# A change to a kernel

A Trainium2 kernel in raw Bass. Each change is traced through the code before it is run; then its result is given, and at the end why.

## The inputs

The reference program's inputs, by name, type and shape:

~~~text
L0_attn_a_x: float32 [1, 2048, 128]
L0_attn_a_W_qkv: float32 [128, 384]
L0_attn_a_q_scale: float32 [128]
L0_attn_a_k_scale: float32 [128]
L0_attn_a_W_out: float32 [128, 128]
L0_attn_b_key_w: float32 [128, 128]
L0_attn_b_key_b: float32 [128]
L0_attn_b_vq_w: float32 [256, 128]
L0_attn_b_out_w: float32 [128, 128]
L0_attn_b_out_b: float32 [128]
L0_ffn_W_r: float32 [128, 128]
L0_ffn_W_k: float32 [128, 128]
L0_ffn_W_v: float32 [128, 128]
L0_ffn_mu_r: float32 [128]
L0_ffn_mu_k: float32 [128]
L1_attn_a_Wq: float32 [128, 128]
L1_attn_a_Wk: float32 [128, 128]
L1_attn_a_Wv: float32 [128, 128]
L1_attn_a_Wo: float32 [128, 128]
L1_attn_a_gn_w: float32 [128]
L1_attn_a_gn_b: float32 [128]
L1_attn_b_Wq: float32 [128, 128]
L1_attn_b_Wk: float32 [128, 128]
L1_attn_b_Wv: float32 [128, 128]
L1_attn_b_Wo: float32 [128, 128]
L1_attn_b_gamma: float32 [128]
L1_attn_b_beta: float32 [128]
L1_attn_b_Wg1: float32 [128, 8]
L1_attn_b_Wg2: float32 [8, 128]
L1_ffn_gate_w: float32 [128, 8]
L1_ffn_w1: float32 [8, 128, 512]
L1_ffn_w2: float32 [8, 512, 128]
L1_ffn_w3: float32 [8, 128, 512]
~~~

## The kernel

This version passes the check below. Parts that the changes do not touch are left out, as marked.

~~~python
import concourse.bass as bass
from concourse import mybir
from contextlib import ExitStack
FP32 = mybir.dt.float32
BF16 = mybir.dt.bfloat16
U32 = mybir.dt.uint32
ACT = mybir.ActivationFunctionType
ALU = mybir.AluOpType
AX = mybir.AxisListType
T = 2048
D = 128
H = 16
HD = D // H
P = 128
NT = T // P
# ... lines 16 to 18 left out
E = 8
F = 512
NF = F // P
TOP = 2
ST = TOP * NT + E - 1
# ... lines 24 to 31 left out
C_IDENT = 0
# ... lines 33 to 37 left out
C_QMASK = C_RANK + E
# ... lines 39 to 42 left out
WEIGHTS = [("qkv", 3 * D), ("wout", D), ("wr", D), ("wk", D), ("wv", D), ("hk", D), ("hv", D), ("hq", D), ("ho", D),
           ("rq", D), ("rk", D), ("rv", D), ("ro", D), ("lq", D), ("lk", D), ("lv", D), ("lo", D), ("lg1", HD),
           ("gate", E)]
VECTORS = ["q_scale", "k_scale", "key_b", "mu_r", "mu_k", "gn_w", "gn_b", "gamma", "beta"]
LOADS = 1 + len(WEIGHTS) + len(VECTORS)
def build(nc, io):
    ctx = ExitStack()
    with ctx:
        def sb(name, shape, dt=FP32):
            return ctx.enter_context(nc.sbuf_tensor(name, shape, dt))
        stage_sems = []
        def sem(name):
            stage_sems.append(nc.alloc_semaphore(name=name))
            return stage_sems[-1]
# ... lines 57 to 75 left out
        w1 = sb("w1", [P, E, F])
        w3 = sb("w3", [P, E, F])
        w2 = sb("w2", [P, E, NF, D])
# ... lines 79 to 81 left out
        arena = sb("arena", [P, 24 * 1024 + 8])
        ps = ctx.enter_context(nc.psum_tensor("ps", [P, 8, CH], FP32))
        ident = cst[:, C_IDENT:C_IDENT + P]
        pick = cst[:, C_PICK:C_PICK + HD * P].rearrange("p (e m) -> p e m", e=HD)
        head_mean = cst[:, C_HEAD:C_HEAD + P]
        rank = cst[:, C_RANK:C_RANK + E]
# ... lines 88 to 92 left out
        slots = [nc.dram_tensor(f"slots{i}", [ST * P, ROW], FP32, kind="Internal").ap() for i in range(2)]
        results = [nc.dram_tensor(f"results{i}", [(TOP * NT + ST) * P, D], FP32, kind="Internal").ap() for i in range(2)]
        slots_cleared = ctx.enter_context(nc.semaphore("slots_cleared"))
        EMPTY1 = E * F // ROW
        empty = [(0, EMPTY1, w2[:].rearrange("p e f d -> p (e f d)")[:, 0:EMPTY1 * ROW].rearrange("p (s c) -> p s c", c=ROW)),
                 (EMPTY1, ST, arena[:, 11 * NT * D:11 * NT * D + (ST - EMPTY1) * ROW].rearrange("p (s c) -> p s c", c=ROW))]
        loaded = ctx.enter_context(nc.semaphore("loaded"))
        moe_loaded = ctx.enter_context(nc.semaphore("moe_loaded"))
# ... lines 101 to 107 left out
        class Norm:
# ... lines 109 to 116 left out
            def vector(self, dve, after=lambda g: None):
# ... lines 118 to 125 left out
                nc.vector.tensor_tensor(sq, diff, diff, ALU.mult)
                nc.vector.tensor_scalar(mean, mean, 0.5, None, ALU.mult)
                link(nc.vector.tensor_scalar(m2, m2, 1.0 / D, self.eps, ALU.mult, ALU.add))
                nc.vector.scalar_tensor_tensor(out=var, in0=sq, scalar=0.25, in1=m2, op0=ALU.mult,
                                               op1=ALU.add).then_inc(self.var_ready, 1)
                for g in range(n // 4):
                    dve.wait_ge(self.rstd_ready, g + 1)
                    for t in range(4 * g, 4 * g + 4):
                        ins = nc.vector.tensor_scalar(self.dst[:, t, :], self.src[:, t, :], small[:, 0, t:t + 1],
                                                      small[:, 5, t:t + 1], ALU.subtract, ALU.mult)
# ... lines 136 to 142 left out
            def tensor(self, pe, groups=None):
                for g in groups or range(self.n // 4):
# ... lines 145 to 147 left out
                    for i in range(4):
                        ins = nc.tensor.transpose(ps[:, self.banks[g % 2], i * P:(i + 1) * P],
                                                  self.dst[:, 4 * g + i, :], ident)
                    ins.then_inc(self.turned, 1)
            def scalar(self, act, groups=None):
                for g in groups or range(self.n // 4):
                    act.wait_ge(self.turned, g + 1)
                    nc.scalar.copy(xT[:, g * CH:(g + 1) * CH], ps[:, self.banks[g % 2], :]).then_inc(self.out, 1)
# ... lines 156 to 216 left out
        def softmax_attention():
# ... lines 218 to 229 left out
            with ExitStack() as mem:
                def own(name, shape, dt=FP32):
                    return mem.enter_context(nc.sbuf_tensor(name, shape, dt))
                spare = w1[:].rearrange("p e f -> p (e f)")
# ... lines 234 to 236 left out
                vg = w3[:].rearrange("p e f -> p (e f)").rearrange("p (b t j m) -> p b t j m", b=2, t=NT, j=GH)
# ... lines 238 to 251 left out
                with nc.Block() as block:
                    @block.vector
                    def _(dve):
                        norm.vector(dve)
                        dve.wait_ge(tables_loaded, 32)
                        nc.vector.tensor_copy(identb, ident)
                        nc.vector.tensor_copy(cstb[:, P:3 * P], cst[:, C_QMASK:C_QMASK + 2 * P])
                        dve.wait_ge(empty_zeroed, len(empty))
                        for a, b, dst in empty:
                            nc.vector.tensor_scalar(dst[:, :, D].bitcast(U32), count[:, TOP * NT + a:TOP * NT + b], float(P), row_number,
                                                    ALU.mult, ALU.add).then_inc(empty_ready, 1)
# ... lines 263 to 269 left out
                        nc.vector.tensor_scalar(qscaled[:], col["q_scale"], float(HD) ** -0.5, None, ALU.mult).then_inc(scaled, 1)
# ... lines 271 to 301 left out
                    def _(act):
                        norm.scalar(act)
                        for t in range(NT):
                            act.wait_ge(projected, t + 1)
                            nc.scalar.copy(qk.rearrange("p (s t) d -> p s t d", s=2)[:, :, t, :],
# ... lines 307 to 327 left out
                with nc.Block() as block:
# ... lines 329 to 361 left out
                    def _(act):
                        act.wait_ge(scaled, 1)
                        def take_mid(g):
                            s, o = g // NC, slice(g % NC * CH, (g % NC + 1) * CH)
                            act.wait_ge(rest_ready, g + 1)
                            nc.scalar.copy(parts[:, s, 1, o], rest[:, s, o]).then_inc(mid, 1)
                        for g in range(2 * NC):
# ... lines 369 to 373 left out
                            nc.scalar.copy(parts[:, s, 0, o], feat[:, s, o]).then_inc(high, 1)
# ... lines 375 to 424 left out
                ST, S, O = 0, 4, 7
                DEPTH = 3
                with nc.Fori(0, 2) as i:
                    with nc.Block() as block:
# ... lines 429 to 456 left out
                        def keep_values(dve, k):
# ... lines 458 to 463 left out
                            for t in range(TPC):
                                ins = nc.vector.tensor_tensor(
                                    ctxt[:, c * TPC + t, bass.ds(i * (2 * GH * HD) + b * GH * HD, GH * HD)].rearrange("p (j d) -> p j d", j=GH),
                                    o[:, t, :, 0:HD],
                                    rec[:, k % 2, t].rearrange("p (j a) -> p j a", a=1).to_broadcast([P, GH, HD]), ALU.mult)
# ... lines 469 to 505 left out
                        def _(pe):
# ... lines 507 to 527 left out
                            def scores(u, j):
# ... lines 529 to 535 left out
                                ins = nc.tensor.matmul(ps[:, ST + j, off:CH], Ks[b][:, j, kt * P:(kt + 1) * P],
                                                       Qs[b][:, j, c * CH + off:(c + 1) * CH], start=True, stop=not diagonal)
                                if diagonal:
                                    ins = nc.tensor.matmul(ps[:, ST + j, off:off + P], identb, kmask, start=False, stop=True)
# ... lines 540 to 551 left out
                            for what, n, *j in PLAN:
# ... lines 553 to 563 left out
                                if what == "turn values":
                                    pe.wait_ge(o_out, n + 1)
                                    m = free_bank(what, n)
                                    for t in range(TPC):
                                        ins = nc.tensor.transpose(ps[:, S + m % DEPTH, t * P:(t + 1) * P],
                                                                  osb[:, n % 2, t * P:(t + 1) * P], ident)
                                    ins.then_inc(ring_ready, 1)
                        @block.scalar
                        def _(act):
                            for what, n, *j in PLAN:
                                if what == "scores":
# ... lines 575 to 578 left out
                                    nc.scalar.activation(probs[:, n % 2, j[0], off:CH], ps[:, ST + j[0], off:CH],
                                                         ACT.Exp).then_inc(exp_done, 1)
                                if what == "values":
                                    k = UNIT[n][0]
                                    if n + 1 == u0[k + 1]:
# ... lines 584 to 586 left out
                                        nc.scalar.copy(osb[:, k % 2, :], ps[:, O, :]).then_inc(o_out, 1)
# ... lines 588 to 593 left out
        def project_out(name, src, weight, source_norm):
            turned = sem(name + "_turned")
            copied = sem(name + "_copied")
            product = sem(name + "_product")
            added = sem(name + "_added")
            with nc.Block() as block:
                @block.sync
                def _(sp):
                    sp.dma_start(w1[:], io["w1"].rearrange("e h f -> h e f")).then_inc(moe_loaded, 16)
                    sp.dma_start(w3[:], io["w3"].rearrange("e h f -> h e f")).then_inc(moe_loaded, 16)
                    sp.dma_start(w2[:], io["w2"].rearrange("e (t f) h -> f e t h", f=P)).then_inc(moe_loaded, 16)
                @block.tensor
                def _(pe):
                    def turn(g):
                        if g >= 2:
                            pe.wait_ge(copied, g - 1)
                        for t in range(TPC):
                            ins = nc.tensor.transpose(ps[:, g % 2, t * P:(t + 1) * P], src[:, g * TPC + t, :], ident)
# ... lines 612 to 614 left out
                    for g in range(NC):
                        pe.wait_ge(copied, g + 1)
# ... lines 617 to 625 left out
                def _(act):
                    for g in range(NC):
                        act.wait_ge(turned, g + 1)
                        nc.scalar.copy(xT[:, g * CH:(g + 1) * CH], ps[:, g % 2, :]).then_inc(copied, 1)
# ... lines 630 to 637 left out
        def channel_mix(name):
# ... lines 639 to 656 left out
            with nc.Block() as block:
                @block.vector
                def _(dve):
                    norm.vector(dve)
                    for c in range(NC):
                        o = slice(c * CH, (c + 1) * CH)
                        dve.wait_ge(differed, c + 1)
                        nc.vector.scalar_tensor_tensor(out=xk[:, o], in0=diff[:, o], scalar=col["mu_k"], in1=xt[:, o],
                                                       op0=ALU.mult, op1=ALU.add)
                        nc.vector.scalar_tensor_tensor(out=xr[:, o], in0=diff[:, o], scalar=col["mu_r"], in1=xt[:, o],
                                                       op0=ALU.mult, op1=ALU.add).then_inc(mixed_r, 1)
                    for c in range(NC):
# ... lines 669 to 672 left out
                        nc.vector.tensor_tensor(rv[:, o], ps[:, 6 + c % 2, :], r[:, o], ALU.mult).then_inc(gated, 1)
# ... lines 674 to 721 left out
        def linear_attention(name, kind):
            wq, wk, wv = {"gated": ("hq", "hk", "hv"), "retention": ("rq", "rk", "rv"), "lightning": ("lq", "lk", "lv")}[kind]
            at = [0]
            def take(words):
                at[0] += words
                return arena[:, at[0] - words:at[0]]
            q = take(2 * CH).rearrange("p (b t) -> p b t", b=2)
            k = take(2 * CH).rearrange("p (b t) -> p b t", b=2)
            dec = take(2 * CH).rearrange("p (b t) -> p b t", b=2)
            vs = take(2 * CH).rearrange("p (b t) -> p b t", b=2)
            upd = take(2 * CH).rearrange("p (b t) -> p b t", b=2)
            SB, ZB = HD + 4, HD
            LAG = 4
            state = take(SB * CH).rearrange("p (b t) -> p b t", b=SB)
            z = take(ZB * CH).rearrange("p (b t) -> p b t", b=ZB)
            vrep = take(HD * P).rearrange("p (e h d) -> p e h d", e=HD, h=H)
            orep = take(HD * P).rearrange("p (e m) -> p e m", e=HD)
            y = take(T)
            gate = take(T)
            g1 = take(2 * CH)[0:HD, :].rearrange("p (b t) -> p b t", b=2)
            negb = take(1)
            VB = 4
            vd = take(VB * CH).rearrange("p (b t) -> p b t", b=VB)
# ... lines 745 to 774 left out
            with nc.Block() as block:
                @block.gpsimd
                def _(pool):
                    norm.gpsimd(pool)
                    wvT = w[wv][:].rearrange("p (h e) -> p h e", e=HD)
                    if kind == "gated":
                        nc.gpsimd.tensor_scalar(negb, col["key_b"], -1.0, None, ALU.mult).then_inc(negb_ready, 1)
                    for e in range(HD):
                        nc.gpsimd.tensor_copy(vrep[:, e], wvT[:, :, e:e + 1].to_broadcast([P, H, HD])).then_inc(rep_ready, 1)
                    for n in range(NC * HD):
# ... lines 785 to 789 left out
                        nc.gpsimd.tensor_tensor(z[:, n % ZB, :], state[:, n % SB, :], q[:, c % 2, :], ALU.mult).then_inc(z_ready, 1)
# ... lines 791 to 805 left out
                def _(dve):
                    norm.vector(dve)
                    def update(n):
# ... lines 809 to 823 left out
                        nc.vector.tensor_tensor(upd[:, n % 2, :], v_in, k[:, n // HD % 2, :], ALU.mult).then_inc(upd_ready, 1)
                    update(0)
                    for n in range(NC * HD):
# ... lines 827 to 836 left out
                        nc.vector.tensor_tensor_scan(
                            out=state[:, n % SB, :], data0=a, data1=upd[:, n % 2, :],
                            initial=0.0 if c == 0 else state[:, (n - HD) % SB, CH - 1:CH],
                            op0=ALU.mult, op1=ALU.add).then_inc(scanned, 1)
# ... lines 841 to 849 left out
                def copy_out(act, c):
                    act.wait_ge(z_used, (c + 1) * HD)
                    nc.scalar.copy(y[:, c * CH:(c + 1) * CH], ps[:, 6 + c % 2, :]).then_inc(sum_out, 1)
                @block.scalar
                def _(act):
                    def take_kq(c):
# ... lines 856 to 864 left out
                        elif kind == "retention":
                            nc.scalar.copy(k[:, c % 2, :], pk).then_inc(kq_out, 1)
                        else:
                            nc.scalar.activation(k[:, c % 2, :], pk, ACT.Silu).then_inc(kq_out, 1)
                        act.wait_ge(kq_ready, 2 * c + 2)
                        pq = ps[:, 3, :]
                        if kind == "gated":
                            nc.scalar.copy(q[:, c % 2, :], pq).then_inc(kq_out, 1)
                        elif kind == "retention":
                            nc.scalar.mul(q[:, c % 2, :], pq, float(HD) ** -0.5).then_inc(kq_out, 1)
                        else:
                            nc.scalar.activation(q[:, c % 2, :], pq, ACT.Silu).then_inc(kq_out, 1)
# ... lines 877 to 879 left out
                    for n in range(NC * HD):
                        c, e = n // HD, n % HD
                        if kind == "lightning" and n in by_pe:
# ... lines 883 to 886 left out
                            nc.scalar.activation(vs[:, m % 2, :], ps[:, 4 + m % 2, :], ACT.Silu).then_inc(v_out, 1)
                        if e == 1 and c + 1 < NC:
# ... lines 889 to 891 left out
                            nc.scalar.activation(v_full[:, c % 2, :], ps[:, 0, :],
                                                 ACT.Silu if kind == "lightning" else ACT.Copy).then_inc(v_full_out, 1)
                        if e == 2 and kind == "lightning":
                            act.wait_ge(g_ready, c + 1)
                            nc.scalar.copy(g1[:, c % 2, :], ps[0:HD, 1, :]).then_inc(g_out, 1)
                        if e == 3 and kind == "lightning":
                            act.wait_ge(gate_ready, c + 1)
                            nc.scalar.copy(gate[:, c * CH:(c + 1) * CH], ps[:, 1, :]).then_inc(gate_out, 1)
# ... lines 900 to 984 left out
        def retention_out(name, y, z):
# ... lines 986 to 999 left out
            with nc.Block() as block:
                @block.vector
                def _(dve):
# ... lines 1003 to 1007 left out
                    link(nc.vector.tensor_tensor(dev[:, 1:2], dev[:, 0:1], dev[:, 0:1], ALU.mult))
# ... lines 1009 to 1012 left out
                    link(nc.vector.tensor_tensor(sc[:, 3:4], sc[:, 2:3], col["gn_w"], ALU.mult))
                    for c in range(NC):
                        o = slice(c * CH, (c + 1) * CH)
                        nc.vector.tensor_scalar(yn[:, o], y[:, o], sc[:, 0:1], sc[:, 3:4], ALU.subtract, ALU.mult).then_inc(scaled, 1)
# ... lines 1017 to 1046 left out
        def lightning_out(name, y, gate):
# ... lines 1048 to 1051 left out
            added = sem(name + "_added")
            with nc.Block() as block:
                @block.vector
                def _(dve):
                    norm.vector(dve)
                    for c in range(NC):
                        o = slice(c * CH, (c + 1) * CH)
                        dve.wait_ge(norm.turned, c + 1)
                        nc.vector.tensor_scalar(xT[:, o], ps[:, c % 2, :], col["gamma"], col["beta"], ALU.mult, ALU.add).then_inc(norm.out, 1)
                    for c in range(NC):
                        x_statistics(dve, added, c - 1)
                        dve.wait_ge(product, c + 1)
                        xs = x[:, c * TPC:(c + 1) * TPC, :].rearrange("p t d -> p (t d)")
                        nc.vector.tensor_tensor(xs, ps[:, 2 + c % 2, :], xs, ALU.add).then_inc(added, 1)
                    x_statistics(dve, added, NC - 1)
                @block.scalar
                def _(act):
                    for c in range(NC):
                        o = slice(c * CH, (c + 1) * CH)
                        nc.scalar.activation(gate[:, o], gate[:, o], ACT.Sigmoid).then_inc(gate_ready, 1)
                @block.gpsimd
                def _(pool):
                    norm.gpsimd(pool)
                    for c in range(NC):
                        o = slice(c * CH, (c + 1) * CH)
                        pool.wait_ge(norm.out, c + 1)
                        pool.wait_ge(gate_ready, c + 1)
                        nc.gpsimd.tensor_tensor(xT[:, o], xT[:, o], gate[:, o], ALU.mult).then_inc(gated, 1)
                @block.tensor
                def _(pe):
                    norm.tensor(pe)
                    for c in range(NC):
                        pe.wait_ge(gated, c + 1)
                        if c >= 2:
                            pe.wait_ge(added, c - 1)
                        for t in range(TPC):
                            ins = nc.tensor.matmul(ps[:, 2 + c % 2, t * P:(t + 1) * P],
                                                   xT[:, c * CH + t * P:c * CH + (t + 1) * P], w["lo"][:], start=True, stop=True)
                        ins.then_inc(product, 1)
        def experts(name, slot_rows, result_rows, last):
            at = [0]
            def take(words):
                at[0] += words
                return arena[:, at[0] - words:at[0]]
            lg, l2, eq, oh1, oh2, ex, msk, t0, place = (take(NT * E).rearrange("p (t e) -> p t e", e=E) for _ in range(9))
            both = take(NT * E).rearrange("p (t e) -> p t e", e=E)
            m1, m2, mx, s1, s2 = (take(NT).rearrange("p (t a) -> p t a", a=1) for _ in range(5))
            carry, tot, upto = (take(NT * E).rearrange("p (e t) -> p e t", e=E) for _ in range(3))
            over = take(E * NT).rearrange("p (e t) -> p e t", e=E)
            tiles, tiles_upto, first_slot, ones8 = (take(E) for _ in range(4))
            before = take(P)
            ones = take(P)
            passed = take(ST * E).rearrange("p (s e) -> p s e", e=E)
            expert_f = take(ST)
            expert_of = take(ST).bitcast(U32)
            spot = take(TOP * NT).rearrange("p (k t) -> p k t", k=TOP)
            slot_of = take(TOP * NT).bitcast(U32).rearrange("p (k t) -> p k t", k=TOP)
            sent = take(TOP * NT * ROW).rearrange("p (k t c) -> p k t c", k=TOP, t=NT)
# ... lines 1110 to 1117 stand in the diff
            takes = back.rearrange("p b t s -> p (b t s)").rearrange("p (b t s) -> p b t s", b=2, t=NT)
            near, apart, seat = take(NT), take(NT), take(NT)
            norm = Norm(name, x, sent[:, 0, :, 0:D], NT, 1e-5)
# ... lines 1121 to 1129 stand in the diff
            y_back = [sem(f"{name}_y_back{g}") for g in range(NC)]
            x_stored = sem(name + "_x_stored")
            gate32 = take(P // NC)
            logitsT = take(CH)
            weights_ready, second_weighted = sem(name + "_weights_ready"), sem(name + "_second_weighted")
            gate_ready, logits_out = sem(name + "_gate_ready"), sem(name + "_logits_out")
            x_added = sem(name + "_x_added")
            with nc.Block() as block:
                @block.vector
                def _(dve):
                    nc.vector.memset(ones, 1.0)
                    nc.vector.memset(ones8, 1.0)
                    nc.vector.tensor_scalar(before, cst[:, C_QMASK:C_QMASK + P], 0.0, None, ALU.is_lt)
                    nc.vector.tensor_scalar(sent[:, :, :, D].bitcast(U32), count[:, 0:TOP * NT].rearrange("p (k t) -> p k t", k=TOP),
                                            float(P), row_number, ALU.mult, ALU.add)
                    nc.vector.tensor_scalar(carry, count[:, 0:NT].rearrange("p (a t) -> p a t", a=1).to_broadcast([P, E, NT]),
                                            0.0, None, ALU.is_gt)
                    norm.vector(dve)
                    link = Chain(dve, link_sem)
                    def wide(a):
                        return a.to_broadcast([P, NT, E])
                    def per_expert(a):
                        return a.rearrange("p (a e) -> p a e", a=1).to_broadcast([P, NT, E])
                    def first_max(src, m, onehot):
                        link(nc.vector.tensor_reduce(out=m[:, :, 0], in_=src, axis=AX.X, op=ALU.max))
                        link(nc.vector.tensor_tensor(eq, src, wide(m), ALU.is_equal))
                        link(nc.vector.tensor_tensor(eq, eq, per_expert(rank), ALU.mult))
                        link(nc.vector.tensor_reduce(out=mx[:, :, 0], in_=eq, axis=AX.X, op=ALU.max))
                        link(nc.vector.tensor_tensor(onehot, eq, wide(mx), ALU.is_equal))
                    def multiplier(k, src, m, s):
                        link(nc.vector.scalar_tensor_tensor(out=msk, in0=lg, scalar=-1.0, in1=lg, op0=ALU.mult, op1=ALU.max))
                        link(nc.vector.tensor_tensor(msk, msk, wide(m), ALU.max))
                        link(nc.vector.tensor_tensor(t0, wide(m), lg, ALU.subtract))
                        link(nc.vector.scalar_tensor_tensor(out=msk, in0=msk, scalar=0.02, in1=t0, op0=ALU.mult, op1=ALU.is_ge))
                        nc.vector.tensor_tensor(t0, src, wide(m), ALU.subtract).then_inc(exp_in, 1)
                        dve.wait_ge(exp_out, k)
                        link(nc.vector.tensor_tensor(ex, ex, msk, ALU.mult))
                        link(nc.vector.tensor_reduce(out=s[:, :, 0], in_=ex, axis=AX.X, op=ALU.add))
                        nc.vector.reciprocal(s, s).then_inc(weights_ready, 1)
                        dve.wait_ge(weights_ready, k)
                    dve.wait_ge(logits, 1)
                    nc.vector.tensor_copy(logitsT, ps[:, 2, :]).then_inc(logits_out, 1)
                    dve.wait_ge(logits, 2)
                    link(nc.vector.tensor_copy(lg.rearrange("p (c t) e -> p c t e", c=NC),
                                               ps[:, 3, :].rearrange("p (t c m) -> p c t m", t=TPC, c=NC)[:, :, :, 0:E]))
                    first_max(lg, m1, oh1)
                    link(nc.vector.scalar_tensor_tensor(out=l2, in0=oh1, scalar=NEG, in1=lg, op0=ALU.mult, op1=ALU.add))
                    first_max(l2, m2, oh2)
                    nc.vector.tensor_tensor(both, oh1, oh2, ALU.add).then_inc(chosen, 1)
                    dve.wait_ge(counted, 1)
                    link(nc.vector.tensor_copy(tot, ps[:, 3, NT * E:2 * NT * E].rearrange("p (t e) -> p e t", e=E)))
                    link(nc.vector.tensor_tensor_scan(upto.rearrange("p e t -> p (e t)"), carry.rearrange("p e t -> p (e t)"),
                                                      tot.rearrange("p e t -> p (e t)"), 0.0, ALU.mult, ALU.add))
                    link(nc.vector.scalar_tensor_tensor(
                        out=over, in0=count[:, 0:NT].rearrange("p (a t) -> p a t", a=1).to_broadcast([P, E, NT]), scalar=float(P),
                        in1=upto[:, :, NT - 1:NT].to_broadcast([P, E, NT]), op0=ALU.mult, op1=ALU.is_lt))
                    link(nc.vector.tensor_reduce(out=tiles, in_=over, axis=AX.X, op=ALU.add))
                    link(nc.vector.tensor_tensor_scan(tiles_upto, ones8, tiles, 0.0, ALU.mult, ALU.add))
                    link(nc.vector.tensor_tensor(first_slot, tiles_upto, tiles, ALU.subtract))
                    link(nc.vector.tensor_tensor(place, upto.rearrange("p e t -> p t e"), tot.rearrange("p e t -> p t e"), ALU.subtract))
                    link(nc.vector.scalar_tensor_tensor(out=place, in0=per_expert(first_slot), scalar=float(P), in1=place,
                                                        op0=ALU.mult, op1=ALU.add))
                    link(nc.vector.tensor_tensor(place, place, ps[:, 3, 0:NT * E].rearrange("p (t e) -> p t e", e=E), ALU.add))
                    link(nc.vector.tensor_tensor(t0, oh1, place, ALU.mult))
                    link(nc.vector.tensor_reduce(out=spot[:, 0, :], in_=t0, axis=AX.X, op=ALU.add))
                    link(nc.vector.tensor_tensor(t0, oh2, place, ALU.mult))
                    link(nc.vector.tensor_reduce(out=spot[:, 1, :], in_=t0, axis=AX.X, op=ALU.add))
                    nc.vector.tensor_copy(slot_of, spot).then_inc(slots_known, 1)
                    nc.vector.tensor_tensor(apart, spot[:, 0, :], spot[:, 1, :], ALU.subtract).then_inc(seat_link, 1)
                    def find_takers(s):
                        dve.wait_ge(seat_link, 3 * s + 1)
                        if s >= 1:
                            dve.wait_ge(takes_ready, 2 * s)
                        nc.vector.scalar_tensor_tensor(out=near, in0=spot[:, 0, :], scalar=float(s * P), in1=apart, op0=ALU.is_ge,
                                                       op1=ALU.mult).then_inc(seat_link, 1)
                        dve.wait_ge(seat_link, 3 * s + 2)
                        nc.vector.scalar_tensor_tensor(out=near, in0=spot[:, 0, :], scalar=float((s + 1) * P), in1=near, op0=ALU.is_lt,
                                                       op1=ALU.mult).then_inc(seat_link, 1)
                        dve.wait_ge(seat_link, 3 * s + 3)
                        nc.vector.scalar_tensor_tensor(out=seat, in0=spot[:, 1, :], scalar=-float(s * P), in1=near, op0=ALU.add,
                                                       op1=ALU.add).then_inc(seat_link, 1)
                        dve.wait_ge(seat_link, 3 * s + 4)
                        if s >= 2:
                            dve.wait_ge(x_turned, s - 1)
                        for half in (0, 1):
                            t = slice(half * NT // 2, (half + 1) * NT // 2)
                            nc.vector.tensor_tensor(takes[:, s % 2, t], count.rearrange("p (a s) -> p a s", a=1).to_broadcast([P, NT // 2, P]),
                                                    seat[:, t].rearrange("p (t a) -> p t a", a=1).to_broadcast([P, NT // 2, P]),
                                                    ALU.is_equal).then_inc(takes_ready, 1)
                    find_takers(0)
                    link(nc.vector.tensor_tensor(passed, count[:, 0:ST].rearrange("p (s a) -> p s a", a=1).to_broadcast([P, ST, E]),
                                                 tiles_upto.rearrange("p (a e) -> p a e", a=1).to_broadcast([P, ST, E]), ALU.is_ge))
                    link(nc.vector.tensor_reduce(out=expert_f, in_=passed, axis=AX.X, op=ALU.add))
                    nc.vector.tensor_scalar(expert_of, expert_f, float(E - 1), None, ALU.min).then_inc(slots_known, 1)
                    find_takers(1)
                    def take_turned(s):
                        dve.wait_ge(x_turned, s + 1)
# ... lines 1227 to 1244 stand in the diff
                            if s >= YB:
                                dve.wait_ge(y_stored[s % YB], 16 * (s // YB))
                            nc.vector.tensor_copy(y[:, s % YB, :], ps[:, 7, 0:D]).then_inc(y_ready, 1)
                    multiplier(1, lg, m1, s1)
                    multiplier(2, l2, m2, s2)
                    for g in range(NC):
                        dve.wait_ge(y_back[g], 16 * TOP)
                        chunk = slice(g * TPC, (g + 1) * TPC)
                        for t in range(g * TPC, (g + 1) * TPC):
                            ins = nc.vector.scalar_tensor_tensor(out=x[:, t, :], in0=back[:, 0, t, :], scalar=s1[:, t, :],
                                                                 in1=x[:, t, :], op0=ALU.mult, op1=ALU.add)
                        ins.then_inc(x_added, 1)
                        dve.wait_ge(x_added, 2 * g + 1)
                        dve.wait_ge(second_weighted, g + 1)
                        nc.vector.tensor_tensor(x[:, chunk, :], x[:, chunk, :], back[:, 1, chunk, :], ALU.add).then_inc(x_added, 1)
                        dve.wait_ge(x_added, 2 * g + 2)
                        if not last:
                            statistics(range(g * TPC, (g + 1) * TPC), x)
                @block.gpsimd
                def _(pool):
                    norm.gpsimd(pool)
                    nc.gpsimd.memset(gate32, 0.0).then_inc(gate_ready, 1)
                    pool.wait_ge(gate_ready, 1)
                    nc.gpsimd.tensor_copy(gate32[:, 0:E], w["gate"][:]).then_inc(gate_ready, 1)
                    pool.wait_ge(sent_ready, NC)
                    pool.wait_ge(slots_known, 1)
                    for t in range(NT):
                        for k in range(TOP):
                            nc.gpsimd.indirect_dma_start(
                                out=slot_rows, out_offset=bass.IndirectOffsetOnAxis(ap=slot_of[:, k, t:t + 1], axis=0),
                                in_=sent[:, k, t, :], in_offset=None).then_inc(dispatched, 16)
                    for s in range(ST):
                        for i, (a, b) in enumerate(LOADS_OF_SLOTS):
                            if s == a:
                                pool.wait_ge(slots_loaded[i], 16)
                        pool.wait_ge(y_ready, s + 1)
                        nc.gpsimd.indirect_dma_start(
                            out=result_rows, out_offset=bass.IndirectOffsetOnAxis(ap=xs[:, s, D:ROW].bitcast(U32), axis=0),
                            in_=y[:, s % YB, :], in_offset=None).then_inc(y_stored[s % YB], 16)
                @block.sync
                def _(sp):
                    sp.wait_ge(dispatched, 16 * TOP * NT)
                    for i, done in enumerate(slots_loaded):
                        a, b = LOADS_OF_SLOTS[i]
                        sp.dma_start(xs[:, a:b, :], slot_rows[a * P:b * P, :].rearrange("(s p) c -> p s c", p=P)).then_inc(done, 16)
                    for b in range(YB):
                        sp.wait_ge(y_stored[b], 16 * len(range(b, ST, YB)))
                    for g in range(NC):
                        for k in range(TOP):
                            r = k * T + g * CH
                            sp.dma_start(back[:, k, g * TPC:(g + 1) * TPC, :],
                                         result_rows[r:r + CH, :].rearrange("(t p) d -> p t d", p=P)).then_inc(y_back[g], 16)
                    if last:
                        for g in range(NC):
                            sp.wait_ge(x_added, 2 * (g + 1))
                            t = slice(g * TPC, (g + 1) * TPC)
                            sp.dma_start(io["out"].rearrange("a (t p) d -> p (a t) d", p=P)[:, t, :], x[:, t, :]).then_inc(x_stored, 16)
                        sp.wait_ge(x_stored, 16 * NC)
                @block.scalar
                def _(act):
                    norm.scalar(act)
# ... lines 1306 to 1323 stand in the diff
                    act.wait_ge(weights_ready, 2)
                    for g in range(NC):
                        act.wait_ge(y_back[g], 16 * TOP)
                        for t in range(g * TPC, (g + 1) * TPC):
                            ins = nc.scalar.mul(back[:, 1, t, :], back[:, 1, t, :], s2[:, t, :])
                        ins.then_inc(second_weighted, 1)
                @block.tensor
                def _(pe):
                    norm.tensor(pe)
                    pe.wait_ge(gate_ready, 2)
                    for c in range(NC):
                        pe.wait_ge(norm.out, c + 1)
                        ins = nc.tensor.matmul(ps[c * 32:c * 32 + 32, 2, :], gate32, xT[:, c * CH:(c + 1) * CH], start=True, stop=True)
                    ins.then_inc(logits, 1)
                    pe.wait_ge(logits_out, 1)
                    for t in range(TPC):
                        ins = nc.tensor.transpose(ps[:, 3, t * P:(t + 1) * P], logitsT[:, t * P:(t + 1) * P], ident)
                    ins.then_inc(logits, 1)
                    pe.wait_ge(chosen, 1)
                    sel = both.rearrange("p t e -> p (t e)")
                    nc.tensor.matmul(ps[:, 3, 0:NT * E], before, sel, start=True, stop=True)
                    nc.tensor.matmul(ps[:, 3, NT * E:2 * NT * E], ones, sel, start=True, stop=True).then_inc(counted, 1)
                    pe.wait_ge(moe_loaded, 48)
                    pe.wait_ge(slots_known, 2)
                    expert = {}
                    def turn_x(s):
                        if s >= 1:
                            pe.wait_ge(xsT_ready, s)
                        if s < EARLY:
                            for t in range(NT):
                                if t % (NT // 2) == 0:
                                    pe.wait_ge(takes_ready, 2 * s + 1 + t // (NT // 2))
                                ins = nc.tensor.matmul(ps[:, 6, 0:P], sent[:, 0, t, 0:D], takes[:, s % 2, t, :],
                                                       start=t == 0, stop=t == NT - 1)
                            ins.then_inc(x_turned, 1)
                            return
                        for i, (a, b) in enumerate(LOADS_OF_SLOTS):
                            if s == a:
                                pe.wait_ge(slots_loaded[i], 16)
                        nc.tensor.transpose(ps[:, 6, 0:P], xs[:, s, 0:D], ident).then_inc(x_turned, 1)
                    turn_x(0)
                    for i in range(ST + 2):
# ... lines 1366 to 1384 stand in the diff
                        if s >= 0:
                            pe.wait_ge(hidT_ready, s + 1)
                            if s >= 1:
                                pe.wait_ge(y_ready, s)
                            for f in range(NF):
                                ins = nc.tensor.matmul(ps[:, 7, 0:D], hidT[:, s % 2, f, :], w2[:, expert[s], f, :],
                                                       start=f == 0, stop=f == NF - 1)
                            ins.then_inc(down_ready, 1)
        softmax_attention()
        channel_mix("f0")
        linear_attention("g", "gated")
        channel_mix("f1")
        end_stage()
        linear_attention("r", "retention")
        experts("m0", slots[0], results[0], last=False)
        linear_attention("l", "lightning")
        end_stage()
        experts("m1", slots[1], results[1], last=True)
def constants():
    import numpy as np
    c = np.zeros((P, C_F32), np.float32)
    c[:, C_IDENT:C_IDENT + P] = np.eye(P)
    ch = np.arange(P)
    for e in range(HD):
        c[ch, C_PICK + e * P + ch // HD * HD + e] = 1.0
    c[:, C_HEAD:C_HEAD + P] = (ch[:, None] // HD == ch[None, :] // HD) / HD
    h = ch // HD
    c[:, C_RET] = 1.0 - 2.0 ** (-5.0 - h * (8.0 / H))
    start = 2.0 ** (-2.0 ** (-(np.log2(H) - 3)))
    slope = np.array([start * start ** i for i in range(H)], np.float32) * np.float32(1.0 + 1e-05)
    c[:, C_LT] = np.exp(-slope.astype(np.float64))[h]
    c[:, C_RANK:C_RANK + E] = E - np.arange(E)
    c[:, C_QMASK:C_QMASK + P] = np.where(ch[None, :] > ch[:, None], NEG, 0.0)
    c[:, C_KMASK:C_KMASK + P] = np.where(ch[:, None] > ch[None, :], NEG, 0.0)
    c[:, C_COUNT:C_PART] = np.arange(C_PART - C_COUNT)
    c[:, C_PART] = ch
    return c
def kernel(**inputs):
    import numpy as np
    import concourse.bacc as bacc
    from concourse.bass_utils import run_bass_kernel_spmd
    a = {k: np.asarray(v) for k, v in inputs.items()}
    vq = a["L0_attn_b_vq_w"]
    given = {
        "x": a["L0_attn_a_x"], "cst": constants(),
        "qkv": a["L0_attn_a_W_qkv"], "wout": a["L0_attn_a_W_out"],
        "wr": a["L0_ffn_W_r"].T, "wk": a["L0_ffn_W_k"].T, "wv": a["L0_ffn_W_v"].T,
        "hk": a["L0_attn_b_key_w"].T, "hv": vq[:D].T, "hq": vq[D:].T, "ho": a["L0_attn_b_out_w"].T,
        "rq": a["L1_attn_a_Wq"].T, "rk": a["L1_attn_a_Wk"].T, "rv": a["L1_attn_a_Wv"].T, "ro": a["L1_attn_a_Wo"].T,
        "lq": a["L1_attn_b_Wq"], "lk": a["L1_attn_b_Wk"], "lv": a["L1_attn_b_Wv"], "lo": a["L1_attn_b_Wo"],
        "lg1": a["L1_attn_b_Wg1"], "lg2": a["L1_attn_b_Wg2"], "gate": a["L1_ffn_gate_w"],
        "out_b": a["L0_attn_b_out_b"], "w1": a["L1_ffn_w1"], "w2": a["L1_ffn_w2"], "w3": a["L1_ffn_w3"],
        "q_scale": a["L0_attn_a_q_scale"], "k_scale": a["L0_attn_a_k_scale"], "key_b": a["L0_attn_b_key_b"],
        "mu_r": a["L0_ffn_mu_r"], "mu_k": a["L0_ffn_mu_k"], "gn_w": a["L1_attn_a_gn_w"], "gn_b": a["L1_attn_a_gn_b"],
        "gamma": a["L1_attn_b_gamma"], "beta": a["L1_attn_b_beta"],
    }
    nc = bacc.Bacc("TRN2", target_bir_lowering=False, num_devices=1)
    arrays, io = {}, {}
    for name, v in given.items():
        v = np.ascontiguousarray(v)
        arrays["in_" + name] = v
        io[name] = nc.dram_tensor("in_" + name, v.shape, mybir.dt.from_np(v.dtype), kind="ExternalInput").ap()
    io["out"] = nc.dram_tensor("out_x", (1, T, D), FP32, kind="ExternalOutput").ap()
    build(nc, io)
    r = run_bass_kernel_spmd(nc, [arrays], core_ids=[0])
    return r.results[0]["out_x"]
~~~

## The check

Each version is built for the chip and then run in the instruction-level simulator with its race detector on. The run must end, and the outputs must be finite and agree with the reference within bounds. A version can fail by a data race, a semaphore race, a deadlock, NaN or inf, wrong values, a read of memory that it has not written, or a refusal by the build. The simulator fills memory that was never written with NaN and refuses most reads of bytes that still belong to an earlier tile.

## Change 1, to the kernel above

~~~diff
--- before.py
+++ after.py
@@ -1110,8 +1110,9 @@
             xs = take(ST * ROW).rearrange("p (s c) -> p s c", c=ROW)
             xsT = take(2 * P).rearrange("p (b t) -> p b t", b=2)
             act_a = take(2 * F).rearrange("p (b f) -> p b f", b=2)
-            hid = take(2 * F).rearrange("p (b f) -> p b f", b=2)
-            hidT = take(2 * F).rearrange("p (b f t) -> p b f t", b=2, f=NF)
+            UB = 3
+            hidT = take(UB * F).rearrange("p (b f t) -> p b f t", b=UB, f=NF)
+            w_up = take(UB * 2 * F).rearrange("p (b k f t) -> p b k f t", b=UB, k=2, f=NF)
             YB = EARLY + 2
             y = take(YB * D).rearrange("p (b d) -> p b d", b=YB)
             back = take(TOP * NT * D).rearrange("p (k t d) -> p k t d", k=TOP, t=NT)
@@ -1121,9 +1122,9 @@
             LOADS_OF_SLOTS = [(EARLY, 7), (7, 11), (0, EARLY), (11, 15), (15, 27), (27, ST)]
             logits, link_sem, exp_in, exp_out, chosen, counted, sent_ready, slots_known = (sem(f"{name}_{n}") for n in (
                 "logits", "link", "exp_in", "exp_out", "chosen", "counted", "sent_ready", "slots_known"))
-            dispatched, x_turned, xsT_ready, up_ready, silu_out, hid_ready, hid_turned, hidT_ready, down_ready, y_ready = (
-                sem(f"{name}_{n}") for n in ("dispatched", "x_turned", "xsT_ready", "up_ready", "silu_out", "hid_ready",
-                                             "hid_turned", "hidT_ready", "down_ready", "y_ready"))
+            dispatched, x_turned, xsT_ready, up_ready, silu_out, hidT_ready, w1_copied, w3_copied, down_ready, y_ready = (
+                sem(f"{name}_{n}") for n in ("dispatched", "x_turned", "xsT_ready", "up_ready", "silu_out", "hidT_ready",
+                                             "w1_copied", "w3_copied", "down_ready", "y_ready"))
             slots_loaded = [sem(f"{name}_slots_loaded{i}") for i in range(len(LOADS_OF_SLOTS))]
             seat_link, takes_ready = sem(name + "_seat_link"), sem(name + "_takes_ready")
             y_stored = [sem(f"{name}_y_stored{i}") for i in range(YB)]
@@ -1227,18 +1228,29 @@
                         if s >= 2:
                             dve.wait_ge(up_ready, s - 1)
                         nc.vector.tensor_copy(xsT[:, s % 2, :], ps[:, 6, 0:P]).then_inc(xsT_ready, 1)
+                    def copy_w3(s):
+                        if s >= UB:
+                            dve.wait_ge(up_ready, s - UB + 1)
+                        e = nc.vector.value_load(expert_of[0:1, s:s + 1], min_val=0, max_val=E - 1)
+                        nc.vector.tensor_copy(w_up[:, s % UB, 1].rearrange("p f t -> p (f t)"), w3[:, e, :]).then_inc(w3_copied, 1)
+                    dve.wait_ge(moe_loaded, 48)
+                    dve.wait_ge(slots_known, 2)
+                    copy_w3(0)
                     take_turned(0)
+                    copy_w3(1)
                     for i in range(ST + 2):
+                        if i + 2 < ST:
+                            copy_w3(i + 2)
                         if i + 2 < EARLY:
                             find_takers(i + 2)
                         if i + 1 < ST:
                             take_turned(i + 1)
                         if i < ST:
                             dve.wait_ge(silu_out, i + 1)
-                            if i >= 2:
-                                dve.wait_ge(hid_turned, i - 1)
-                            nc.vector.tensor_tensor(hid[:, i % 2, :], ps[:, 2 + i % 2, :], act_a[:, i % 2, :],
-                                                    ALU.mult).then_inc(hid_ready, 1)
+                            if i >= UB:
+                                dve.wait_ge(down_ready, i - UB + 1)
+                            nc.vector.tensor_tensor(hidT[:, i % UB].rearrange("p f t -> p (f t)"), ps[:, UB + i % UB, :], act_a[:, i % 2, :],
+                                                    ALU.mult).then_inc(hidT_ready, 1)
                         s = i - 2
                         if s >= 0:
                             dve.wait_ge(down_ready, s + 1)
@@ -1306,18 +1318,22 @@
                     for g in range(NC):
                         t = slice(g * TPC, (g + 1) * TPC)
                         nc.scalar.copy(sent[:, 1, t, 0:D], sent[:, 0, t, 0:D]).then_inc(sent_ready, 1)
-                    for i in range(ST + 1):
-                        if i < ST:
-                            act.wait_ge(up_ready, i + 1)
-                            if i >= 2:
-                                act.wait_ge(hid_ready, i - 1)
-                            nc.scalar.activation(act_a[:, i % 2, :], ps[:, i % 2, :], ACT.Silu).then_inc(silu_out, 1)
-                        s = i - 1
-                        if s >= 0:
-                            act.wait_ge(hid_turned, s + 1)
-                            if s >= 2:
-                                act.wait_ge(down_ready, s - 1)
-                            nc.scalar.copy(hidT[:, s % 2, :, :].rearrange("p f t -> p (f t)"), ps[:, 4 + s % 2, :]).then_inc(hidT_ready, 1)
+                    def copy_w1(s):
+                        if s >= UB:
+                            act.wait_ge(up_ready, s - UB + 1)
+                        e = nc.scalar.value_load(expert_of[0:1, s:s + 1], min_val=0, max_val=E - 1)
+                        nc.scalar.copy(w_up[:, s % UB, 0].rearrange("p f t -> p (f t)"), w1[:, e, :]).then_inc(w1_copied, 1)
+                    act.wait_ge(moe_loaded, 48)
+                    act.wait_ge(slots_known, 2)
+                    copy_w1(0)
+                    copy_w1(1)
+                    for i in range(ST):
+                        if i + 2 < ST:
+                            copy_w1(i + 2)
+                        act.wait_ge(up_ready, i + 1)
+                        if i >= 2:
+                            act.wait_ge(hidT_ready, i - 1)
+                        nc.scalar.activation(act_a[:, i % 2, :], ps[:, i % UB, :], ACT.Silu).then_inc(silu_out, 1)
                     for k in (1, 2):
                         act.wait_ge(exp_in, k)
                         nc.scalar.activation(ex, t0, ACT.Exp).then_inc(exp_out, 1)
@@ -1366,19 +1382,14 @@
                         if i < ST:
                             expert[i] = nc.tensor.value_load(expert_of[0:1, i:i + 1], min_val=0, max_val=E - 1)
                             pe.wait_ge(xsT_ready, i + 1)
-                            if i >= 2:
-                                pe.wait_ge(hid_ready, i - 1)
-                            nc.tensor.matmul(ps[:, i % 2, :], xsT[:, i % 2, :], w1[:, expert[i], :], start=True, stop=True)
-                            nc.tensor.matmul(ps[:, 2 + i % 2, :], xsT[:, i % 2, :], w3[:, expert[i], :],
-                                             start=True, stop=True).then_inc(up_ready, 1)
-                        s = i - 1
-                        if 0 <= s < ST:
-                            pe.wait_ge(hid_ready, s + 1)
-                            if s >= 2:
-                                pe.wait_ge(hidT_ready, s - 1)
-                            for f in range(NF):
-                                ins = nc.tensor.transpose(ps[:, 4 + s % 2, f * P:(f + 1) * P], hid[:, s % 2, f * P:(f + 1) * P], ident)
-                            ins.then_inc(hid_turned, 1)
+                            if i >= UB:
+                                pe.wait_ge(hidT_ready, i - UB + 1)
+                            for k, copied in ((0, w1_copied), (1, w3_copied)):
+                                pe.wait_ge(copied, i + 1)
+                                for f in range(NF):
+                                    ins = nc.tensor.matmul(ps[:, k * UB + i % UB, f * P:(f + 1) * P], w_up[:, i % UB, k, f, :],
+                                                           xsT[:, i % 2, :], start=True, stop=True)
+                            ins.then_inc(up_ready, 1)
                         if i + 1 < ST:
                             turn_x(i + 1)
                         s = i - 2
~~~

### Trace

**Step 1, the hunks in order.**
- Hunk 1: `hid` goes. `hidT` becomes three slots (`UB = 3`). New `w_up` has three slots of two 512-word rows. All are in `arena`.
- Hunk 2: `hid_ready` and `hid_turned` go; `w1_copied` and `w3_copied` arrive.
- Hunk 3 (DVE): `copy_w3` copies `w3[:, e, :]` into `w_up[..., 1]`. The product goes to `hidT[:, i % UB]`, from bank `UB + i % UB`.
- Hunk 4 (ACT): `copy_w1` copies into `w_up[..., 0]`. Silu reads bank `i % UB`. The copy to `hidT` goes.
- Hunk 5 (PE): up products are made transposed in banks `k * UB + i % UB`. The transposes of `hid` go.

**Step 2, space.** The printed takes up to `slot_of` make 2614 words (ST = 39). `ROW` is taken as 129, since `D:ROW` serves as a one-column offset. Then `sent` 4128, `xs` 5031, `xsT` 256 and `act_a` 1024 give 13053. `hidT` 1536 and `w_up` 3072 give 17661. `EARLY` is unseen; `(EARLY, 7)` suggests at most 6, so `y` is at most 1024, giving 18685. `back` 4096, `near/apart/seat` 48, `gate32` 32 and `logitsT` 512 reach 23373 of 24584. The slack is 1211 words, or 4844 bytes: 98336 bytes capacity minus 93492 used. It fits on the printed takes.

**Step 3, layout of the new product.** lhsT is `w_up[:, i % UB, k, f, :]`, K = 128 model rows by M = 128 hidden columns; rhs is `xsT`, 128 by 128 tokens. The output is hidden within chunk f by tokens, at columns f*128 to f*128+127. That is the `(f t)` order of `hidT`. Four such outputs fill one 2 KiB bank. Each uses `start=True, stop=True`, so clearing has_written bits over the bank leaves the neighbours' data alone.

**Step 4, sources of the copies.** Are w1, w3 and `expert_of` ready? Both engines wait `moe_loaded, 48`, which is three DMAs of 16, and `slots_known, 2`, whose second increment is on the `expert_of` write. ACT and DVE may read and write SBUF. `value_load` comes after both waits.

**Step 5, reuse of `w_up`.** `copy_w3(3)` waits `up_ready` 1, so up(0), the slot's reader, has completed. `copy_w3(38)` waits 36, up(35), slot 2. `copy_w1` has the same wait. PE waits `copied, i + 1` for each half before reading it. MATMULs complete in program order, so `up_ready` on the last one covers all eight.

**Step 6, banks.** Up(3) overwrites banks 0 and 3 after `hidT_ready` 1. DVE's product 0 read bank 3 and had waited `silu_out` 1, so both readers are finished. Banks 6 and 7 stay with turning and down. At the start, bank 3 holds the counts; DVE's last read of it precedes `slots_known` 2 and is linked. Bank 2 was drained by `logits_out`.

**Step 7, `act_a` and `xsT`.** Silu(2) waits `hidT_ready` 1, so product 0 has read slot 0. `take_turned(2)` waits `up_ready` 1. Both two-slot buffers have a release matching their depth.

**Step 8, deadlock.** First trips: ACT makes w1 copies 0, 1, 2. DVE makes w3 copy 0, `xsT` 0, w3 copies 1 and 2, then waits `x_turned` 2, which PE gives after up(0). At i = 3 DVE needs `up_ready` 3, `x_turned` 5, `silu_out` 4 and `down_ready` 1. PE gives `x_turned` 5 after up(3), which needs only `hidT_ready` 1, `xsT_ready` 4 and copies 4. ACT's `copy_w1(5)` needs `up_ready` 3. For the last trips the `i + 2 < ST` guard stops copies at 38, and i = 39, 40 only drain down(37) and down(38). No cycle appears.

**Step 9, who reads `hidT`, and at which slot?** The writer is now `hidT[:, i % UB]`, modulo 3. The reader stands after hunk 5, which ends at `s = i - 2`, and is unchanged: `hidT[:, s % 2, f, :]`. By hand:
- s = 0: written 0, read 0.
- s = 1: written 1, read 1.
- s = 2: written 2, read 0.
- s = 3: written 0, read 1.
- s = 4: written 1, read 0.
- s = 5: written 2, read 1.

From s = 2 most slot tiles are multiplied from another tile's hidden values. The bytes are written and finite, since slots 0 and 1 are filled by i = 1, so this is no uninitialised read.

**Step 10, do the waits order those misplaced reads?** Product i waits `down_ready, i - UB + 1`, so down(i-3) is finished and no later one need be. Down(s) waits `hidT_ready, s + 1` and `y_ready, s`; the latter increments in DVE trip s+1, after product s+1 on its strict FIFO.
- Down(2) reads slot 0 after product 3, whose write precedes the y copy giving `y_ready` 2. Product 4 goes to slot 1. This is stale-index data, without an evident race.
- Down(4) reads slot 0, and product 6 writes slot 0 (6 % 3 = 0). Product 6 waits `silu_out` 7 and `down_ready` 4, which is down(3). Before it, DVE waits `x_turned` 8 and `up_ready` 6. PE issues up(6) and turn_x(7) ahead of down(4), so all those values are available while down(4) is unfinished.
- In reverse, down(4) waits `hidT_ready` 5 and `y_ready` 4; turn_x(7) waits `xsT_ready` 7. All come from DVE trip 5 or earlier, before product 6.

Nothing orders PE's read of `hidT[:, 0]` in down(4) against DVE's write in product 6. Down(5) and product 7 meet likewise in slot 1.

**Step 11, other places.** The y ring and bank 7 keep their waits: down(s) waits `y_ready, s`, and `y_stored` is untouched. `back` still loads only after all `y_stored`, long after `takes` is done.

**Step 12, weighing.** One fault has two faces: the reader's `s % 2` against the writer's `i % UB`. The numbers become wrong from s = 2 on every schedule, but only the comparison after the run shows it. The unordered pair, down(4) against product 6, is met during the run in stage m0, where the race detector is active. The expected first failure is a data race on `hidT`. Wrong values remain the alternative if the detector does not report that pair.

Verdict before the run: it fails with a data race (chance of passing: 2 in 100).

### Result

The version failed with a data race.

~~~text
RaceCondition: Single-core race (core 0)
WRITE(arena) without proper synchronization with prior op READ(arena) which is PE instruction #3160, but this WRITE is only synchronized with PE instructions through #3159.
Prior Instruction I-9577 :  PE Matmult out=[dt.float32@ps_set+3584:[[4096, 128], [1, 128]]] in=[dt.float32@w2_set:R[PE_tmp_9575][[4096, 128], [1, 128]], dt.float32@arena_set+13053:[[24584, 128], [1, 128]]] start_tensor_calc=True stop_tensor_calc=False tile_size=(128, 128) tile_position=(0, 0) 
Current Instruction I-7165 : DVE TensorTensor wait:S[m0_down_ready]>=4 out=[dt.float32@arena_set+13053:[[24584, 128], [1, 512]]] in=[dt.float32@ps_set+1536:[[4096, 128], [1, 512]], dt.float32@arena_set+12029:[[24584, 128], [1, 512]]] op=AluOpType.mult  update:S[m0_hidT_ready]++1
~~~

## Trying a fix

Step 9 found the index and step 10 this pair: PE instruction #3160 reads `hidT` at arena word 13053, slot 0, and the DVE write that waits `m0_down_ready` >= 4 is product 6. The read is down(4), indexed `s % 2`; only #3159 and earlier are covered. With the writer kept at `i % UB`, a repair must read slot `s % UB`.

~~~diff
--- before.py
+++ after.py
@@ -1399,5 +1399,5 @@
                                 pe.wait_ge(y_ready, s)
                             for f in range(NF):
-                                ins = nc.tensor.matmul(ps[:, 7, 0:D], hidT[:, s % 2, f, :], w2[:, expert[s], f, :],
+                                ins = nc.tensor.matmul(ps[:, 7, 0:D], hidT[:, s % UB, f, :], w2[:, expert[s], f, :],
                                                        start=f == 0, stop=f == NF - 1)
                             ins.then_inc(down_ready, 1)
~~~

With `s % UB`, down(s) reads the slot product s wrote, and product s+3 waits `down_ready` s+1, which down(s) gives. `hidT_ready` s+1 orders the write before the read. No wait or space total changes, so the deadlock count of step 8 stands. The remaining risk is a second fault hidden by this early stop, such as the expert registers or the last trips in m1; the other printed slot indices match their depths. Chance of passing: 88 in 100.

The patched version passed the check.

The run confirms the one-line patch in the simulator; the patched version was not run on a chip. It cures the fault: each down product reads the slot that its own product wrote, and the existing `down_ready` waits then cover the last reader. No wait is added, and the three slots and transposed up products stay, so nothing is given up. The second fault that the forecast allowed for did not show.

## Why change 1 failed

A reader must index the slot that holds its data, and the rewrite of a slot must be ordered after the last read of that physical slot. Before the change, reader and writer both used `s % 2`, and ACT's `act.wait_ge(down_ready, s - 1)` protected the slot.

A chip would be harmed too (not run). The Trainium skill's overview says that engines run in parallel and synchronise only through semaphores. Apart from timing, down(2) waits for `y_ready` 2, given after product 3, so it reads tile 3's values.

The trace in hindsight. The verdict before the run was right. Steps 9 and 10 decided the case and hold: one found the modulo mismatch, the other named the unordered pair.

The message bears out step 2's assumption of `ROW` = 129: 2614 + 4128 + 5031 + 256 + 1024 = 13053. The bound of 6 on `EARLY` remains a guess, since the line that sets it is left out, though both versions got through the build.

Wrong values from s = 2 were not reached by the comparison, because the race ended the first run. The patched version does not have them, since reader and writer share `UB`, and its outputs passed the comparison.

To carry over. When a ring buffer's depth changes, recompute the slot index at every reader, including those outside the edited lines, and check that each rewrite is ordered after the last read of that physical slot.
